# Reordered software pipeline of the DLRM tower: interleaved lookups and transposes, MLP layers issued later, double-buffered pair features

A Trainium2 kernel in raw Bass, reviewed for correctness before it was run.

## The reference

~~~python
import numpy as np
import jax
import jax.numpy as jnp
def _softmax(x, axis=-1):
    return jax.nn.softmax(x, axis=axis)
def _gelu(x):
    return jax.nn.gelu(x, approximate=True)
def _silu(x):
    return jax.nn.silu(x)
def _sigmoid(x):
    return jax.nn.sigmoid(x)
def _layernorm(x, axis=-1, eps=1e-05):
    m = jnp.mean(x, axis=axis, keepdims=True)
    v = jnp.var(x, axis=axis, keepdims=True)
    return (x - m) / jnp.sqrt(v + eps)
def _scatter_add(tgt, idx, src, axis=0):
    return tgt.at[idx].add(src)
def _segment_sum(src, seg, n):
    return jax.ops.segment_sum(src, seg, n)
kernel_name = 'mk_dlrm_tower_d1_rec_r8_31a26a'
def setup_inputs(seed: int=0):
    np.random.seed(seed)
    _w = jnp.asarray
    def _rec_inputs():
        import jax
        import jax.numpy as jnp
        _tk = jax.random.key(seed)
        ids = jnp.stack([jax.random.randint(jax.random.fold_in(_tk, 200 + f), (2048,), 0, v, jnp.int32) for f, v in enumerate([12500, 12500, 1000, 1250, 12500, 12500, 1000, 1000, 1250, 12500, 1000, 125000, 12500, 12500, 1250, 12500, 1000, 12500, 1250, 1000, 1000, 1000, 1000, 1000, 1000, 1000])], axis=1)
        tbl_0 = 0.05 * jax.random.normal(jax.random.fold_in(_tk, 500 + 0), (12500, 128), jnp.float32)
        tbl_1 = 0.05 * jax.random.normal(jax.random.fold_in(_tk, 500 + 1), (12500, 128), jnp.float32)
        tbl_2 = 0.05 * jax.random.normal(jax.random.fold_in(_tk, 500 + 2), (1000, 128), jnp.float32)
        tbl_3 = 0.05 * jax.random.normal(jax.random.fold_in(_tk, 500 + 3), (1250, 128), jnp.float32)
        tbl_4 = 0.05 * jax.random.normal(jax.random.fold_in(_tk, 500 + 4), (12500, 128), jnp.float32)
        tbl_5 = 0.05 * jax.random.normal(jax.random.fold_in(_tk, 500 + 5), (12500, 128), jnp.float32)
        tbl_6 = 0.05 * jax.random.normal(jax.random.fold_in(_tk, 500 + 6), (1000, 128), jnp.float32)
        tbl_7 = 0.05 * jax.random.normal(jax.random.fold_in(_tk, 500 + 7), (1000, 128), jnp.float32)
        tbl_8 = 0.05 * jax.random.normal(jax.random.fold_in(_tk, 500 + 8), (1250, 128), jnp.float32)
        tbl_9 = 0.05 * jax.random.normal(jax.random.fold_in(_tk, 500 + 9), (12500, 128), jnp.float32)
        tbl_10 = 0.05 * jax.random.normal(jax.random.fold_in(_tk, 500 + 10), (1000, 128), jnp.float32)
        tbl_11 = 0.05 * jax.random.normal(jax.random.fold_in(_tk, 500 + 11), (125000, 128), jnp.float32)
        tbl_12 = 0.05 * jax.random.normal(jax.random.fold_in(_tk, 500 + 12), (12500, 128), jnp.float32)
        tbl_13 = 0.05 * jax.random.normal(jax.random.fold_in(_tk, 500 + 13), (12500, 128), jnp.float32)
        tbl_14 = 0.05 * jax.random.normal(jax.random.fold_in(_tk, 500 + 14), (1250, 128), jnp.float32)
        tbl_15 = 0.05 * jax.random.normal(jax.random.fold_in(_tk, 500 + 15), (12500, 128), jnp.float32)
        tbl_16 = 0.05 * jax.random.normal(jax.random.fold_in(_tk, 500 + 16), (1000, 128), jnp.float32)
        tbl_17 = 0.05 * jax.random.normal(jax.random.fold_in(_tk, 500 + 17), (12500, 128), jnp.float32)
        tbl_18 = 0.05 * jax.random.normal(jax.random.fold_in(_tk, 500 + 18), (1250, 128), jnp.float32)
        tbl_19 = 0.05 * jax.random.normal(jax.random.fold_in(_tk, 500 + 19), (1000, 128), jnp.float32)
        tbl_20 = 0.05 * jax.random.normal(jax.random.fold_in(_tk, 500 + 20), (1000, 128), jnp.float32)
        tbl_21 = 0.05 * jax.random.normal(jax.random.fold_in(_tk, 500 + 21), (1000, 128), jnp.float32)
        tbl_22 = 0.05 * jax.random.normal(jax.random.fold_in(_tk, 500 + 22), (1000, 128), jnp.float32)
        tbl_23 = 0.05 * jax.random.normal(jax.random.fold_in(_tk, 500 + 23), (1000, 128), jnp.float32)
        tbl_24 = 0.05 * jax.random.normal(jax.random.fold_in(_tk, 500 + 24), (1000, 128), jnp.float32)
        tbl_25 = 0.05 * jax.random.normal(jax.random.fold_in(_tk, 500 + 25), (1000, 128), jnp.float32)
        _rk = jax.random.fold_in(_tk, 7)
        r_dense = -0.000520686 + 1.00062 * jax.random.normal(jax.random.fold_in(_rk, 101), (2048, 128), jnp.float32)
        W_top1 = 0.0456912 * jax.random.normal(jax.random.fold_in(_tk, 801), (479, 512), jnp.float32)
        W_top2 = 0.0441942 * jax.random.normal(jax.random.fold_in(_tk, 802), (512, 256), jnp.float32)
        W_top3 = 0.0625 * jax.random.normal(jax.random.fold_in(_tk, 803), (256, 1), jnp.float32)
        b_top1 = jnp.zeros((512,), jnp.float32)
        b_top2 = jnp.zeros((256,), jnp.float32)
        return (r_dense, ids, tbl_0, tbl_1, tbl_2, tbl_3, tbl_4, tbl_5, tbl_6, tbl_7, tbl_8, tbl_9, tbl_10, tbl_11, tbl_12, tbl_13, tbl_14, tbl_15, tbl_16, tbl_17, tbl_18, tbl_19, tbl_20, tbl_21, tbl_22, tbl_23, tbl_24, tbl_25, W_top1, b_top1, W_top2, b_top2, W_top3)
    r_dense, ids, tbl_0, tbl_1, tbl_2, tbl_3, tbl_4, tbl_5, tbl_6, tbl_7, tbl_8, tbl_9, tbl_10, tbl_11, tbl_12, tbl_13, tbl_14, tbl_15, tbl_16, tbl_17, tbl_18, tbl_19, tbl_20, tbl_21, tbl_22, tbl_23, tbl_24, tbl_25, W_top1, b_top1, W_top2, b_top2, W_top3 = _rec_inputs()
    def _L0_rec_setup():
        import jax, jax.numpy as jnp
        import numpy as np
        B, NUM_EMBS, D = (2048, 26, 128)
        key = jax.random.key(seed)
        k1, k2 = jax.random.split(key)
        dense = jax.random.normal(k1, (B, D), dtype=jnp.float32)
        embs = jax.random.normal(k2, (B, NUM_EMBS, D), dtype=jnp.float32)
        return {'dense': dense, 'embs': embs}
    _L0_rec_all = _L0_rec_setup()
    _L0_rec_in = {k: v for k, v in _L0_rec_all.items() if k in ()}
    del _L0_rec_all
    return {'r_dense': r_dense, 'ids': ids, 'tbl_0': tbl_0, 'tbl_1': tbl_1, 'tbl_2': tbl_2, 'tbl_3': tbl_3, 'tbl_4': tbl_4, 'tbl_5': tbl_5, 'tbl_6': tbl_6, 'tbl_7': tbl_7, 'tbl_8': tbl_8, 'tbl_9': tbl_9, 'tbl_10': tbl_10, 'tbl_11': tbl_11, 'tbl_12': tbl_12, 'tbl_13': tbl_13, 'tbl_14': tbl_14, 'tbl_15': tbl_15, 'tbl_16': tbl_16, 'tbl_17': tbl_17, 'tbl_18': tbl_18, 'tbl_19': tbl_19, 'tbl_20': tbl_20, 'tbl_21': tbl_21, 'tbl_22': tbl_22, 'tbl_23': tbl_23, 'tbl_24': tbl_24, 'tbl_25': tbl_25, 'W_top1': W_top1, 'b_top1': b_top1, 'W_top2': W_top2, 'b_top2': b_top2, 'W_top3': W_top3}
def reference(r_dense, ids, tbl_0, tbl_1, tbl_2, tbl_3, tbl_4, tbl_5, tbl_6, tbl_7, tbl_8, tbl_9, tbl_10, tbl_11, tbl_12, tbl_13, tbl_14, tbl_15, tbl_16, tbl_17, tbl_18, tbl_19, tbl_20, tbl_21, tbl_22, tbl_23, tbl_24, tbl_25, W_top1, b_top1, W_top2, b_top2, W_top3):
    import jax
    import jax.numpy as jnp
    def _L0_rec_ref(dense, embs):
        import jax, jax.numpy as jnp
        import numpy as np
        B, NUM_EMBS, D = (2048, 26, 128)
        T = jnp.concatenate([dense[:, None, :], embs], axis=1)
        N = T.shape[1]
        Z = jnp.einsum('bnd,bmd->bnm', T, T)
        iu0, iu1 = jnp.triu_indices(N, k=1)
        return Z[:, iu0, iu1]
    e = jnp.stack([tbl_0[ids[:, 0]], tbl_1[ids[:, 1]], tbl_2[ids[:, 2]], tbl_3[ids[:, 3]], tbl_4[ids[:, 4]], tbl_5[ids[:, 5]], tbl_6[ids[:, 6]], tbl_7[ids[:, 7]], tbl_8[ids[:, 8]], tbl_9[ids[:, 9]], tbl_10[ids[:, 10]], tbl_11[ids[:, 11]], tbl_12[ids[:, 12]], tbl_13[ids[:, 13]], tbl_14[ids[:, 14]], tbl_15[ids[:, 15]], tbl_16[ids[:, 16]], tbl_17[ids[:, 17]], tbl_18[ids[:, 18]], tbl_19[ids[:, 19]], tbl_20[ids[:, 20]], tbl_21[ids[:, 21]], tbl_22[ids[:, 22]], tbl_23[ids[:, 23]], tbl_24[ids[:, 24]], tbl_25[ids[:, 25]]], axis=1)
    z = _L0_rec_ref(r_dense, e)
    z = z.reshape(z.shape[0], -1)
    h = jnp.concatenate([z, r_dense], axis=1)
    h = jnp.maximum(h @ W_top1 + b_top1, 0.0)
    h = jnp.maximum(h @ W_top2 + b_top2, 0.0)
    y = h @ W_top3
    return y
_drawn_inputs = setup_inputs
def setup_inputs(seed=0):
    import zlib
    import numpy as np
    out = dict(_drawn_inputs(seed))
    spreads = {'b_top1': (0.0, 0.1), 'b_top2': (0.0, 0.1)}
    factors = {}
    for name, (base, spread) in spreads.items():
        noise = np.random.default_rng([zlib.crc32(name.encode()), seed]).standard_normal(out[name].shape)
        drawn = base * np.exp(spread * noise) if base else spread * noise
        out[name] = jnp.asarray(drawn.astype(out[name].dtype))
    for name, factor in factors.items():
        out[name] = (out[name] * factor).astype(out[name].dtype)
    return out
~~~

## The kernel before

This version passed the check below.

~~~python
from contextlib import ExitStack
import concourse.bass as bass
from concourse import mybir
F32 = mybir.dt.float32
F32R = mybir.dt.float32r
F16 = mybir.dt.float16
I32 = mybir.dt.int32
U32 = mybir.dt.uint32
ALU = mybir.AluOpType
ACT = mybir.ActivationFunctionType
P = 128
ONEHOT = 8
RAWS = 4
MAX_ROUND = 4
LOW_BITS = 12
def plan(table_rows):
    nt = len(table_rows)
    least = min(table_rows)
    small = [f for f in range(nt) if table_rows[f] == least]
    onehot = sorted(small[-(ONEHOT - 1):] + small[:1])
    runs = []
    for n in range(nt + 1):
        if n - 1 in onehot:
            continue
        if runs and runs[-1][-1] == n - 1 and len(runs[-1]) < MAX_ROUND:
            runs[-1].append(n)
        else:
            runs.append([n])
    return onehot, runs
def pair_weight_pieces(nv, half, per_chunk):
    def triu(n, m):
        return n * nv - n * (n + 1) // 2 + m - n - 1
    pieces = []
    for m in range(nv - 1):
        pieces.append((triu(m, m + 1), min(half, nv - 1 - m), m // per_chunk, m % per_chunk * half, 1))
    for n in range(half):
        m = nv - half + n
        while m < nv:
            cnt = min(nv - m, per_chunk - m % per_chunk)
            pieces.append((triu(n, m), cnt, m // per_chunk, m % per_chunk * half + n + nv - m - 1, half - 1))
            m += cnt
    return pieces
def dlrm_tower(nc, r_dense, ids, tables, W1, b1, W2, b2, W3, out):
    B, NT = ids.shape
    D = r_dense.shape[1]
    F1, F2 = W1.shape[1], W2.shape[1]
    NV = NT + 1
    HALF = (NV - 1) // 2
    PAIRS = NV * HALF
    TILES = B // P
    UNITS = TILES // 2
    Q = 2 * P
    NJ, NI = 4, P // 4
    HI = NI // 2
    F1C, F2C = F1 // P, F2 // P
    PC = -(-PAIRS // P)
    MC = NV // PC
    KP = MC * HALF
    WIDE = NV + HALF
    onehot, rounds = plan([t.shape[0] for t in tables])
    NR = len(rounds)
    flat = [n for r in rounds for n in r]
    place = {n: i for i, n in enumerate(flat)}
    V = tables[onehot[0]].shape[0]
    CH = 8
    VP = V // CH
    assert VP * CH == V and VP <= P and V <= 2048 and D == P and UNITS % 2 == 0 and NR % 2 == 1
    assert NV % 2 == 1 and MC * PC == NV and KP <= P and HI * NV <= 512
    w1_pieces = pair_weight_pieces(NV, HALF, MC)
    SHUFFLED = 16 * NJ * PC
    WEIGHTS = 16 * (len(w1_pieces) + 5)
    dots = nc.dram_tensor("dots", (2, NJ, NI * WIDE * Q // NJ), F32, kind="Internal").ap()
    with ExitStack() as ctx:
        def sb(name, shape, dt):
            return ctx.enter_context(nc.sbuf_tensor(name, shape, dt))
        def psum(name, shape, dt):
            return ctx.enter_context(nc.psum_tensor(name, shape, dt))
        def sem(name):
            return ctx.enter_context(nc.semaphore(name))
        T = sb("T", [P, 2, Q, NV], F32)
        tab_hi = sb("tab_hi", [P, ONEHOT, CH, D], F32R)
        tab_lo = sb("tab_lo", [P, ONEHOT, CH, D], F32R)
        hot = sb("hot", [P, 2, CH, Q], F32R)
        rows = sb("rows", [P, 2, len(flat), D], F32)
        gram = sb("gram", [P, NV, Q // NJ], F32)
        pairs = sb("pairs", [P, PC, Q], F32)
        w1 = sb("w1", [P, PC + 1, F1], F32)
        w2 = sb("w2", [P, F1C, F2], F32)
        w3 = sb("w3", [P, F2C], F32)
        bias1 = sb("bias1", [P, F1C], F32)
        bias2 = sb("bias2", [P, F2C], F32)
        h1 = sb("h1", [P, F1C, Q], F32)
        h2 = sb("h2", [P, F2C, 2, P], F32)
        y = sb("y", [P, TILES], F32)
        ids_all = sb("ids_all", [P, TILES, NT], I32)
        ids_hot = sb("ids_hot", [P, ONEHOT * (TILES - 1) + P], F32)
        ids_t = sb("ids_t", [P, UNITS + 1, Q], F16)
        idx = sb("idx", [P, 4, NT], I32)
        ident = sb("ident", [P, P], F32)
        row_no = sb("row_no", [P, CH], F32)
        pick = sb("pick", [P, ONEHOT, P], F16)
        stage = T[:, 1].rearrange("p q n -> p (q n)")
        raw = [stage[:VP, i * CH * D:(i + 1) * CH * D] for i in range(RAWS)]
        top = [stage[:VP, (RAWS + i) * CH * D:(RAWS + i + 1) * CH * D] for i in range(2)]
        look_ps = psum("look_ps", [P, 2, 512], F32)
        ids_ps = psum("ids_ps", [P, 2, 512], F32)
        gram_ps = psum("gram_ps", [P, 2, 512], F32)
        mlp_ps = psum("mlp_ps", [P, 2, 2, Q], F32)
        idx_landed = [sem(f"idx_landed{i}") for i in range(4)]
        dense_landed = [sem(f"dense_landed{i}") for i in range(2)]
        rows_landed = [[sem(f"rows_landed{i}_{r}") for r in range(NR)] for i in range(2)]
        ids_landed = sem("ids_landed")
        raw_landed = [sem(f"raw_landed{i}") for i in range(RAWS)]
        weights_landed = sem("weights_landed")
        dots_stored = sem("dots_stored")
        shuffled = sem("shuffled")
        stored = sem("stored")
        tiles_begun = sem("tiles_begun")
        ident_zero = sem("ident_zero")
        ident_ready = sem("ident_ready")
        pick_zero = sem("pick_zero")
        pick_ready = sem("pick_ready")
        row_no_ready = sem("row_no_ready")
        ids_hot_ready = sem("ids_hot_ready")
        ids_t_zero = sem("ids_t_zero")
        ids_turned = sem("ids_turned")
        ids_t_ready = sem("ids_t_ready")
        top_ready = sem("top_ready")
        hi_ready = sem("hi_ready")
        lo_ready = sem("lo_ready")
        ids_spread = sem("ids_spread")
        hot_ready = sem("hot_ready")
        hot_looked = sem("hot_looked")
        turned = sem("turned")
        look_free = sem("look_free")
        gram_done = sem("gram_done")
        gram_free = sem("gram_free")
        l1_done = sem("l1_done")
        h1_ready = sem("h1_ready")
        l2_done = sem("l2_done")
        h2_ready = sem("h2_ready")
        l3_done = sem("l3_done")
        y_ready = sem("y_ready")
        ids_v = ids.rearrange("(p t) f -> p t f", p=P)
        dense_v = r_dense.rearrange("(p t) d -> p t d", p=P)
        T_tile = [[T[:, par].rearrange("p (j l i) n -> p l n j i", j=NJ, l=2)[:, l] for l in range(2)]
                  for par in range(2)]
        QJ = Q // NJ
        def tile_of(it, a, l):
            return 4 * it + 2 * a + l
        def ids_bank(u):
            banks = [mlp_ps[:, 0].rearrange("p f q -> p (f q)"), mlp_ps[:, 1].rearrange("p f q -> p (f q)"),
                     look_ps[:, 0], look_ps[:, 1]]
            return banks[u // 2][:, u % 2 * Q:(u % 2 + 1) * Q]
        PER_TILE = NR + ONEHOT // 2
        def use_of(it, a, l, i, last=False):
            return ONEHOT + 2 * PER_TILE * (2 * it + a) + (NR if last else PER_TILE) * l + i
        def bank_of(l, i):
            return (PER_TILE * l + i) % 2
        assert ONEHOT % 2 == 0 and (PER_TILE - NR) % 2 == 0
        block = ctx.enter_context(nc.Block())
        @block.sync
        def _(sp):
            def load_idx(it, a, l):
                t, s = tile_of(it, a, l), (2 * a + l) % 4
                sp.dma_start(idx[:, s, :], ids_v[:, bass.ds(t, 1), :].rearrange("p a f -> p (a f)")
                             ).then_inc(idx_landed[s], 16)
            def load_dense(it, a, l):
                t = tile_of(it, a, l)
                sp.dma_start(rows[:, l, place[0], :], dense_v[:, bass.ds(t, 1), :].rearrange("p a d -> p (a d)")
                             ).then_inc(dense_landed[l], 16)
            def load_raw(k):
                if k >= RAWS:
                    sp.wait_ge(lo_ready, k - RAWS + 1)
                sp.dma_start(raw[k % RAWS], tables[onehot[k]].rearrange("(p c) d -> p (c d)", c=CH)
                             ).then_inc(raw_landed[k % RAWS], 16)
            def load_weights():
                for w_row, cnt, c, r, step in w1_pieces:
                    sp.dma_start(w1[r:r + step * (cnt - 1) + 1:step, c, :], W1[w_row:w_row + cnt, :]
                                 ).then_inc(weights_landed, 16)
                sp.dma_start(w1[:, PC, :], W1[PAIRS:PAIRS + D, :]).then_inc(weights_landed, 16)
                sp.dma_start(w2[:], W2.rearrange("(c p) f -> p c f", p=P)).then_inc(weights_landed, 16)
                with nc.allow_non_contiguous_dma(reason="a few hundred words"):
                    sp.dma_start(w3[:], W3.rearrange("(c p) o -> p (c o)", p=P)).then_inc(weights_landed, 16)
                    sp.dma_start(bias1[:], b1.rearrange("(c p) -> p c", p=P)).then_inc(weights_landed, 16)
                    sp.dma_start(bias2[:], b2.rearrange("(c p) -> p c", p=P)).then_inc(weights_landed, 16)
            def unit(it, a, last=False):
                if not last:
                    load_idx(it, a + 1, 0)
                for l in range(2):
                    if not last:
                        sp.wait_ge(turned, 2 * NR + NR * (tile_of(it, a, l) + 1))
                        load_dense(it, a + 1, l)
                        if l == 0:
                            load_idx(it, a + 1, 1)
                sp.wait_ge(gram_free, 2 + 4 * (2 * it + a + 1))
                rows_v = dots[a % 2].rearrange("j (m n i) -> (j m) n i", m=NI, n=WIDE)
                sp.dma_start(rows_v[:, 0:NV, :], gram[:]).then_inc(dots_stored, 16)
                sp.dma_start(rows_v[:, NV:WIDE, :], gram[:, 0:HALF]).then_inc(dots_stored, 16)
                sp.wait_ge(dots_stored, 32 * (2 * it + a + 1))
                for c in range(PC):
                    first, step = MC * c * WIDE + MC * c + 1, WIDE + 1
                    for j in range(NJ):
                        src = dots[a % 2, j, first * QJ:(first + MC * step) * QJ].rearrange("(m x) -> m x", m=MC)
                        sp.dma_start(pairs[0:KP, c, j * QJ:(j + 1) * QJ],
                                     src[:, 0:HALF * QJ].rearrange("m (k i) -> m k i", i=QJ)).then_inc(shuffled, 16)
            load_idx(0, 0, 0)
            sp.dma_start(ids_all[:], ids_v).then_inc(ids_landed, 16)
            load_raw(0)
            load_raw(1)
            load_idx(0, 0, 1)
            load_dense(0, 0, 0)
            load_dense(0, 0, 1)
            for k in range(2, ONEHOT):
                load_raw(k)
            load_weights()
            unit(0, 0)
            with sp.Fori(0, UNITS // 2 - 1) as it:
                unit(it, 1)
                unit(it, 2)
            unit(UNITS // 2 - 1, 1, last=True)
            sp.wait_ge(y_ready, UNITS)
            sp.dma_start(out.rearrange("(p t) o -> p (t o)", p=P), y[:]).then_inc(stored, 16)
            sp.wait_ge(stored, 16)
        @block.gpsimd
        def _(pool):
            nc.gpsimd.memset(ident[:], 0.0).then_inc(ident_zero, 1)
            pool.wait_ge(ident_zero, 1)
            nc.gpsimd.affine_select(out=ident[:], in_=ident[:], compare_op=ALU.not_equal, fill=1.0, base=0,
                                    pattern=[[-1, P]], channel_multiplier=1).then_inc(ident_ready, 1)
            nc.gpsimd.iota(row_no[:], pattern=[[1, CH]], base=0, channel_multiplier=CH,
                           allow_small_or_imprecise_dtypes=True).then_inc(row_no_ready, 1)
            pool.wait_ge(pick_zero, 1)
            nc.gpsimd.affine_select(out=pick[:], in_=pick[:], compare_op=ALU.not_equal, fill=1.0, base=0,
                                    pattern=[[-1, ONEHOT], [0, P]], channel_multiplier=1).then_inc(pick_ready, 1)
            def gather(it, a, l):
                t, s = tile_of(it, a, l), (2 * a + l) % 4
                pool.wait_ge(idx_landed[s], 16 * (it + (2 * a + l) // 4 + 1))
                pool.wait_ge(turned, NR * (t + 1))
                pool.sem_inc(tiles_begun, 1)
                for r in range(NR):
                    for n in rounds[r]:
                        if n == 0:
                            continue
                        pool.indirect_dma_start(
                            rows[:, l, place[n], :], None, tables[n - 1],
                            bass.IndirectOffsetOnAxis(ap=idx[:, s, n - 1:n].bitcast(U32), axis=0),
                        ).then_inc(rows_landed[l][r], 16)
            with pool.Fori(0, UNITS // 2) as it:
                for a in range(2):
                    for l in range(2):
                        gather(it, a, l)
        @block.vector
        def _(dve):
            nc.vector.memset(pick[:], 0.0).then_inc(pick_zero, 1)
            for h in range(2):
                nc.vector.memset(gram_ps[:, h, :], 0.0).then_inc(gram_free, 1)
            nc.vector.memset(ids_t[:], 0.0).then_inc(ids_t_zero, 1)
            nc.vector.memset(ids_hot[:, ONEHOT * TILES:], 0.0).then_inc(ids_hot_ready, 1)
            dve.wait_ge(ids_landed, 16)
            ids_hot_v = ids_hot[:, 0:ONEHOT * TILES].rearrange("p (t k) -> p t k", k=ONEHOT)
            nc.vector.tensor_copy(ids_hot_v[:, :, 0:1], ids_all[:, :, onehot[0]:onehot[0] + 1]).then_inc(ids_hot_ready, 1)
            nc.vector.tensor_copy(ids_hot_v[:, :, 1:], ids_all[:, :, onehot[1]:onehot[-1] + 1]).then_inc(ids_hot_ready, 1)
            def split(k):
                dve.wait_ge(raw_landed[k % RAWS], 16 * (k // RAWS + 1))
                if k >= 2:
                    dve.wait_ge(hi_ready, k - 1)
                nc.vector.tensor_scalar(top[k % 2].bitcast(I32), raw[k % RAWS].bitcast(I32), -(1 << LOW_BITS), None,
                                        ALU.bitwise_and).then_inc(top_ready, 1)
                dve.wait_ge(top_ready, k + 1)
                nc.vector.tensor_tensor(tab_lo[:VP, k].rearrange("p c d -> p (c d)"), raw[k % RAWS], top[k % 2],
                                        ALU.subtract).then_inc(lo_ready, 1)
            def compare(g, k):
                dve.wait_ge(ids_spread, g + 1)
                if not (isinstance(g, int) and g < 2):
                    dve.wait_ge(hot_looked, g - 1)
                nc.vector.tensor_tensor(
                    hot[:VP, k % 2], ids_ps[:VP, k % 2, 0:Q].unsqueeze(1).to_broadcast([VP, CH, Q]),
                    row_no[:VP, :].unsqueeze(2).to_broadcast([VP, CH, Q]), ALU.is_equal).then_inc(hot_ready, 1)
            def gram_out(it, a, l):
                for h in range(2):
                    x = 2 * tile_of(it, a, l) + h
                    dve.wait_ge(gram_done, x + 1)
                    i0 = l * NI + h * HI
                    nc.vector.tensor_copy(
                        gram[:, :, i0:i0 + HI],
                        gram_ps[:, h, 0:HI * NV].rearrange("p (i n) -> p n i", n=NV)).then_inc(gram_free, 1)
            def unit(it, a, last=False):
                g = ONEHOT * (2 * it + a + 1)
                gram_out(it, a, 0)
                if not last:
                    for k in range(2, ONEHOT // 2 + 2):
                        compare(g + k, k)
                gram_out(it, a, 1)
                if not last:
                    for k in range(ONEHOT // 2 + 2, ONEHOT):
                        compare(g + k, k)
            def next_compares(it, a):
                for k in range(2):
                    compare(ONEHOT * (2 * it + a + 1) + k, k)
            dve.wait_ge(row_no_ready, 1)
            split(0)
            compare(0, 0)
            for k in range(1, ONEHOT):
                split(k)
                compare(k, k)
            next_compares(0, 0)
            unit(0, 0)
            with dve.Fori(0, UNITS // 2 - 1) as it:
                next_compares(it, 1)
                unit(it, 1)
                next_compares(it, 2)
                unit(it, 2)
            unit(UNITS // 2 - 1, 1, last=True)
        @block.scalar
        def _(act):
            nc.scalar.nop().then_inc(look_free, 2)
            act.wait_ge(ids_t_zero, 1)
            ids_t_v = ids_t[:].rearrange("p u (j l i) -> p u l j i", j=NJ, l=2)
            for u in range(UNITS):
                act.wait_ge(ids_turned, u // 2 + 1)
                nc.scalar.copy(ids_t_v[0:ONEHOT, u], ids_bank(u)[0:ONEHOT].rearrange("p (l j i) -> p l j i", l=2, j=NJ)
                               ).then_inc(ids_t_ready, 1)
            def hi_out(k):
                act.wait_ge(top_ready, k + 1)
                nc.scalar.copy(tab_hi[:VP, k].rearrange("p c d -> p (c d)"), top[k % 2]).then_inc(hi_ready, 1)
            def hot_out(it, a, k, bank):
                act.wait_ge(hot_looked, ONEHOT * (2 * it + a) + k + 1)
                nc.scalar.copy(T[:, a % 2, :, onehot[k] + 1], look_ps[:, bank, 0:Q]).then_inc(look_free, 1)
            def turn_out(it, a, l):
                for r in range(NR):
                    n, cnt = rounds[r][0], len(rounds[r])
                    act.wait_ge(turned, 2 * NR + NR * tile_of(it, a, l) + r + 1)
                    nc.scalar.copy(T_tile[a % 2][l][:, n:n + cnt],
                                   look_ps[:, bank_of(l, r), 0:cnt * P].rearrange("p (n j i) -> p n j i", n=cnt, j=NJ)
                                   ).then_inc(look_free, 1)
            def h1_out(it, a):
                for f in range(F1C):
                    act.wait_ge(l1_done, F1C // 2 * (2 * it + a) + f // 2 + 1)
                    nc.scalar.activation(h1[:, f], mlp_ps[:, f // 2, f % 2], ACT.Relu, bias=bias1[:, f:f + 1]
                                         ).then_inc(h1_ready, 1)
            def h2_out(it, a):
                act.wait_ge(l2_done, 2 * it + a + 1)
                for f in range(F2C):
                    nc.scalar.activation(h2[:, f].rearrange("p l (j i) -> p j l i", j=NJ),
                                         mlp_ps[:, 0, f].rearrange("p (j l i) -> p j l i", j=NJ, l=2),
                                         ACT.Relu, bias=bias2[:, f:f + 1]
                                         ).then_inc(h2_ready, 1)
            def y_out(it, a):
                act.wait_ge(l3_done, 2 * it + a + 1)
                nc.scalar.copy(y[:, bass.ds(tile_of(it, a, 0), 2)], mlp_ps[:, 1, 0, 0:2]).then_inc(y_ready, 1)
            def unit(it, a, first=False, last=False):
                turn_out(it, a, 0)
                if not first:
                    h1_out(it, a - 1)
                    h2_out(it, a - 1)
                if not last:
                    for k in range(ONEHOT // 2):
                        hot_out(it, a + 1, k, bank_of(0, NR + k))
                if not first:
                    y_out(it, a - 1)
                turn_out(it, a, 1)
                if not last:
                    for k in range(ONEHOT // 2, ONEHOT):
                        hot_out(it, a + 1, k, bank_of(1, NR + k - ONEHOT // 2))
            for k in range(ONEHOT):
                hi_out(k)
                if k >= 1:
                    hot_out(0, 0, k - 1, (k - 1) % 2)
            hot_out(0, 0, ONEHOT - 1, (ONEHOT - 1) % 2)
            act.wait_ge(weights_landed, WEIGHTS)
            unit(0, 0, first=True)
            with act.Fori(0, UNITS // 2 - 1) as it:
                unit(it, 1)
                unit(it, 2)
            end = UNITS // 2 - 1
            unit(end, 1, last=True)
            h1_out(end, 1)
            h2_out(end, 1)
            y_out(end, 1)
        @block.tensor
        def _(pe):
            nc.tensor.nop().then_inc(turned, 2 * NR)
            def spread(it, a, k):
                pe.matmul(ids_ps[:, k % 2, 0:Q], pick[:, k], ids_t[:, unit_no(it, a)], start=True, stop=True
                          ).then_inc(ids_spread, 1)
            def unit_no(it, a):
                return 2 * it + a
            def lookup(it, a, k, use, bank, prologue=False):
                g = ONEHOT * (2 * it + a) + k
                pe.wait_ge(hot_ready, g + 1)
                if k + 2 < ONEHOT:
                    spread(it, a, k + 2)
                else:
                    spread(it, a + 1, k + 2 - ONEHOT)
                if prologue:
                    pe.wait_ge(hi_ready, k + 1)
                    pe.wait_ge(lo_ready, k + 1)
                pe.wait_ge(look_free, use + 1)
                for c in range(CH):
                    for half, w in enumerate((tab_hi, tab_lo)):
                        mm = pe.matmul(look_ps[:, bank, 0:Q], w[:VP, k, c], hot[:VP, k % 2, c],
                                       start=(c == 0 and half == 0), stop=(c == CH - 1 and half == 1))
                mm.then_inc(hot_looked, 1)
            def turn(it, a, l, last=False):
                use = 2 * it + a + 1
                pe.wait_ge(dense_landed[l], 16 * use)
                for r in range(NR):
                    pe.wait_ge(rows_landed[l][r], 16 * (len(rounds[r]) - (0 in rounds[r])) * use)
                    pe.wait_ge(look_free, use_of(it, a, l, r, last) + 1)
                    for i, n in enumerate(rounds[r]):
                        mm = pe.transpose(look_ps[:, bank_of(l, r), i * P:(i + 1) * P], rows[:, l, place[n], :], ident[:])
                    mm.then_inc(turned, 1)
            def products(it, a, l, last=False):
                t = tile_of(it, a, l)
                pe.wait_ge(look_free, 2 + use_of(it, a, l, NR, last))
                for h in range(2):
                    pe.wait_ge(gram_free, 2 * t + h + 1)
                    for i in range(HI):
                        for j in range(NJ):
                            q = (j * 2 + l) * NI + h * HI + i
                            mm = pe.matmul(gram_ps[32 * j:32 * j + NV, h, i * NV:(i + 1) * NV],
                                           T[:, a % 2, q, :], T[:, a % 2, q, 0:NV], start=True, stop=True)
                    mm.then_inc(gram_done, 1)
            def layer1(it, a):
                pe.wait_ge(shuffled, SHUFFLED * (2 * it + a + 1))
                for f in range(F1C):
                    for c in range(PC + 1):
                        kk = P if c == PC else KP
                        rhs = T[:, a % 2, :, 0] if c == PC else pairs[:kk, c]
                        mm = pe.matmul(mlp_ps[:, f // 2, f % 2], w1[:kk, c, f * P:(f + 1) * P], rhs,
                                       start=(c == 0), stop=(c == PC))
                    if f % 2:
                        mm.then_inc(l1_done, 1)
            def layer2(it, a):
                for f in range(F2C):
                    for c in range(F1C):
                        if f == 0:
                            pe.wait_ge(h1_ready, F1C * (2 * it + a) + (c + 1 if c >= 2 else 2))
                        mm = pe.matmul(mlp_ps[:, 0, f], w2[:, c, f * P:(f + 1) * P], h1[:, c],
                                       start=(c == 0), stop=(c == F1C - 1))
                mm.then_inc(l2_done, 1)
            def layer3(it, a):
                pe.wait_ge(h2_ready, F2C * (2 * it + a + 1))
                for l in range(2):
                    for c in range(F2C):
                        mm = pe.matmul(mlp_ps[:, 1, 0, l:l + 1], h2[:, c, l], w3[:, c:c + 1],
                                       start=(c == 0), stop=(c == F2C - 1))
                mm.then_inc(l3_done, 1)
            def unit(it, a, first=False, last=False):
                turn(it, a, 0, last)
                if not first:
                    layer1(it, a - 1)
                products(it, a, 0, last)
                if not first:
                    layer2(it, a - 1)
                if not last:
                    for k in range(ONEHOT // 2):
                        lookup(it, a + 1, k, use_of(it, a, 0, NR + k), bank_of(0, NR + k))
                if not first:
                    layer3(it, a - 1)
                turn(it, a, 1, last)
                products(it, a, 1, last)
                if not last:
                    for k in range(ONEHOT // 2, ONEHOT):
                        i = NR + k - ONEHOT // 2
                        lookup(it, a + 1, k, use_of(it, a, 1, i), bank_of(1, i))
            pe.wait_ge(ident_ready, 1)
            pe.wait_ge(ids_hot_ready, 3)
            for t in range(TILES):
                mm = pe.transpose(ids_bank(t // 2)[:, (t % 2) * P:(t % 2 + 1) * P],
                                  ids_hot[:, t * ONEHOT:t * ONEHOT + P], ident[:])
                if t % 4 == 3:
                    mm.then_inc(ids_turned, 1)
            pe.wait_ge(pick_ready, 1)
            pe.wait_ge(ids_t_ready, UNITS)
            spread(0, 0, 0)
            spread(0, 0, 1)
            for k in range(ONEHOT):
                lookup(0, 0, k, k, k % 2, prologue=True)
            pe.wait_ge(weights_landed, WEIGHTS)
            unit(0, 0, first=True)
            with pe.Fori(0, UNITS // 2 - 1) as it:
                unit(it, 1)
                unit(it, 2)
            end = UNITS // 2 - 1
            unit(end, 1, last=True)
            layer1(end, 1)
            layer2(end, 1)
            layer3(end, 1)
_INS = ['r_dense', 'ids'] + [f'tbl_{i}' for i in range(26)] + ['W_top1', 'b_top1', 'W_top2', 'b_top2', 'W_top3']
def kernel(**inputs):
    import numpy as _np
    import concourse.bacc as _bacc
    from concourse import mybir as _mybir
    from concourse.bass_utils import run_bass_kernel_spmd as _run
    nc = _bacc.Bacc("TRN2", target_bir_lowering=False, num_devices=1)
    arrays, args = {}, []
    for name in _INS:
        a = _np.ascontiguousarray(inputs[name])
        arrays[f"in_{name}_dram"] = a
        args.append(nc.dram_tensor(f"in_{name}_dram", a.shape, _mybir.dt.from_np(a.dtype), kind="ExternalInput").ap())
    out = nc.dram_tensor("out_0_dram", (inputs['r_dense'].shape[0], 1), _mybir.dt.float32, kind="ExternalOutput").ap()
    dlrm_tower(nc, args[0], args[1], args[2:28], *args[28:33], out)
    r = _run(nc, [arrays], core_ids=[0])
    return r.results[0]["out_0_dram"]
~~~

## The change

The change interleaves one-hot lookups with the embedding transposes so that the tensor engine always has ready work while the scalar engine evacuates `look_ps`. Explicit sequences (`START`, `FIRST`, `ORDER`, `LAST`) give each use of the two lookup banks its number and bank. The MLP of the previous unit moves later in each unit, so the DRAM shuffle of pair products has longer to land. `pairs` therefore gets two slots, and the vector engine waits on `dots_stored` before reusing `gram`. The weight wait moves to the first MLP layer, and the last two units' MLPs run back to back at the end.

~~~diff
--- before.py
+++ after.py
@@ -82,9 +82,9 @@
         tab_lo = sb("tab_lo", [P, ONEHOT, CH, D], F32R)
         hot = sb("hot", [P, 2, CH, Q], F32R)
         rows = sb("rows", [P, 2, len(flat), D], F32)
         gram = sb("gram", [P, NV, Q // NJ], F32)
-        pairs = sb("pairs", [P, PC, Q], F32)
+        pairs = sb("pairs", [P, 2, PC, Q], F32)
         w1 = sb("w1", [P, PC + 1, F1], F32)
         w2 = sb("w2", [P, F1C, F2], F32)
         w3 = sb("w3", [P, F2C], F32)
         bias1 = sb("bias1", [P, F1C], F32)
@@ -151,14 +151,27 @@
         def ids_bank(u):
             banks = [mlp_ps[:, 0].rearrange("p f q -> p (f q)"), mlp_ps[:, 1].rearrange("p f q -> p (f q)"),
                      look_ps[:, 0], look_ps[:, 1]]
             return banks[u // 2][:, u % 2 * Q:(u % 2 + 1) * Q]
-        PER_TILE = NR + ONEHOT // 2
-        def use_of(it, a, l, i, last=False):
-            return ONEHOT + 2 * PER_TILE * (2 * it + a) + (NR if last else PER_TILE) * l + i
-        def bank_of(l, i):
-            return (PER_TILE * l + i) % 2
-        assert ONEHOT % 2 == 0 and (PER_TILE - NR) % 2 == 0
+        turns = [[("turn", l, r) for r in range(NR)] for l in range(2)]
+        looks = [("look", k) for k in range(ONEHOT)]
+        EARLY = ONEHOT // 2
+        STEP0 = ONEHOT // 2 + 1
+        START = looks[:EARLY] + turns[0] + looks[EARLY:]
+        FIRST = looks[:STEP0] + turns[1][:2] + [looks[STEP0]] + turns[1][2:4] + [looks[STEP0 + 1]] + turns[1][4:] \
+            + looks[STEP0 + 2:]
+        ORDER = turns[0][:2] + [looks[0]] + turns[0][2:4] + [looks[1]] + turns[0][4:] + looks[2:STEP0] \
+            + FIRST[STEP0:]
+        LAST = turns[0] + turns[1]
+        assert len(START) + len(FIRST) == ONEHOT + len(ORDER) and len(ORDER) % 2 == 0 and ONEHOT % 2 == 0
+        def use_of(it, a, key, order):
+            if order is START:
+                return START.index(key)
+            if order is FIRST:
+                return len(START) + FIRST.index(key)
+            return ONEHOT + len(ORDER) * (2 * it + a) + order.index(key)
+        def bank_of(key, order):
+            return use_of(0, 0, key, order) % 2
         block = ctx.enter_context(nc.Block())
         @block.sync
         def _(sp):
             def load_idx(it, a, l):
@@ -201,9 +214,9 @@
                 for c in range(PC):
                     first, step = MC * c * WIDE + MC * c + 1, WIDE + 1
                     for j in range(NJ):
                         src = dots[a % 2, j, first * QJ:(first + MC * step) * QJ].rearrange("(m x) -> m x", m=MC)
-                        sp.dma_start(pairs[0:KP, c, j * QJ:(j + 1) * QJ],
+                        sp.dma_start(pairs[0:KP, a % 2, c, j * QJ:(j + 1) * QJ],
                                      src[:, 0:HALF * QJ].rearrange("m (k i) -> m k i", i=QJ)).then_inc(shuffled, 16)
             load_idx(0, 0, 0)
             sp.dma_start(ids_all[:], ids_v).then_inc(ids_landed, 16)
             load_raw(0)
@@ -277,40 +290,39 @@
                 nc.vector.tensor_tensor(
                     hot[:VP, k % 2], ids_ps[:VP, k % 2, 0:Q].unsqueeze(1).to_broadcast([VP, CH, Q]),
                     row_no[:VP, :].unsqueeze(2).to_broadcast([VP, CH, Q]), ALU.is_equal).then_inc(hot_ready, 1)
             def gram_out(it, a, l):
+                if l == 0 and not (isinstance(it, int) and (it, a) == (0, 0)):
+                    dve.wait_ge(dots_stored, 32 * (2 * it + a))
                 for h in range(2):
-                    x = 2 * tile_of(it, a, l) + h
-                    dve.wait_ge(gram_done, x + 1)
+                    dve.wait_ge(gram_done, 2 * tile_of(it, a, l) + h + 1)
                     i0 = l * NI + h * HI
                     nc.vector.tensor_copy(
                         gram[:, :, i0:i0 + HI],
                         gram_ps[:, h, 0:HI * NV].rearrange("p (i n) -> p n i", n=NV)).then_inc(gram_free, 1)
             def unit(it, a, last=False):
                 g = ONEHOT * (2 * it + a + 1)
+                if not last:
+                    for k in range(2, STEP0):
+                        compare(g + k, k)
                 gram_out(it, a, 0)
                 if not last:
-                    for k in range(2, ONEHOT // 2 + 2):
+                    for k in range(STEP0, ONEHOT + 2):
                         compare(g + k, k)
                 gram_out(it, a, 1)
-                if not last:
-                    for k in range(ONEHOT // 2 + 2, ONEHOT):
-                        compare(g + k, k)
-            def next_compares(it, a):
-                for k in range(2):
-                    compare(ONEHOT * (2 * it + a + 1) + k, k)
+            split(0)
+            split(1)
             dve.wait_ge(row_no_ready, 1)
-            split(0)
             compare(0, 0)
-            for k in range(1, ONEHOT):
+            compare(1, 1)
+            for k in range(2, ONEHOT):
                 split(k)
                 compare(k, k)
-            next_compares(0, 0)
+            compare(ONEHOT, 0)
+            compare(ONEHOT + 1, 1)
             unit(0, 0)
             with dve.Fori(0, UNITS // 2 - 1) as it:
-                next_compares(it, 1)
                 unit(it, 1)
-                next_compares(it, 2)
                 unit(it, 2)
             unit(UNITS // 2 - 1, 1, last=True)
         @block.scalar
         def _(act):
@@ -323,19 +335,21 @@
                                ).then_inc(ids_t_ready, 1)
             def hi_out(k):
                 act.wait_ge(top_ready, k + 1)
                 nc.scalar.copy(tab_hi[:VP, k].rearrange("p c d -> p (c d)"), top[k % 2]).then_inc(hi_ready, 1)
-            def hot_out(it, a, k, bank):
+            def hot_out(it, a, k, order):
                 act.wait_ge(hot_looked, ONEHOT * (2 * it + a) + k + 1)
-                nc.scalar.copy(T[:, a % 2, :, onehot[k] + 1], look_ps[:, bank, 0:Q]).then_inc(look_free, 1)
-            def turn_out(it, a, l):
-                for r in range(NR):
+                nc.scalar.copy(T[:, a % 2, :, onehot[k] + 1], look_ps[:, bank_of(("look", k), order), 0:Q]
+                               ).then_inc(look_free, 1)
+            def turn_out(it, a, l, first_round, end_round, order):
+                for r in range(first_round, end_round):
                     n, cnt = rounds[r][0], len(rounds[r])
                     act.wait_ge(turned, 2 * NR + NR * tile_of(it, a, l) + r + 1)
                     nc.scalar.copy(T_tile[a % 2][l][:, n:n + cnt],
-                                   look_ps[:, bank_of(l, r), 0:cnt * P].rearrange("p (n j i) -> p n j i", n=cnt, j=NJ)
-                                   ).then_inc(look_free, 1)
+                                   look_ps[:, bank_of(("turn", l, r), order), 0:cnt * P].rearrange(
+                                       "p (n j i) -> p n j i", n=cnt, j=NJ)).then_inc(look_free, 1)
             def h1_out(it, a):
+                act.wait_ge(weights_landed, WEIGHTS)
                 for f in range(F1C):
                     act.wait_ge(l1_done, F1C // 2 * (2 * it + a) + f // 2 + 1)
                     nc.scalar.activation(h1[:, f], mlp_ps[:, f // 2, f % 2], ACT.Relu, bias=bias1[:, f:f + 1]
                                          ).then_inc(h1_ready, 1)
@@ -348,34 +362,46 @@
                                          ).then_inc(h2_ready, 1)
             def y_out(it, a):
                 act.wait_ge(l3_done, 2 * it + a + 1)
                 nc.scalar.copy(y[:, bass.ds(tile_of(it, a, 0), 2)], mlp_ps[:, 1, 0, 0:2]).then_inc(y_ready, 1)
-            def unit(it, a, first=False, last=False):
-                turn_out(it, a, 0)
-                if not first:
+            def unit(it, a, order):
+                if order is ORDER:
+                    turn_out(it, a, 0, 0, 2, order)
+                    hot_out(it, a + 1, 0, order)
+                    turn_out(it, a, 0, 2, 4, order)
+                    hot_out(it, a + 1, 1, order)
+                    turn_out(it, a, 0, 4, NR, order)
+                for k in range(2 if order is ORDER else 0, STEP0):
+                    hot_out(it, a + 1, k, order)
+                turn_out(it, a, 1, 0, 2, order)
+                hot_out(it, a + 1, STEP0, order)
+                turn_out(it, a, 1, 2, 4, order)
+                hot_out(it, a + 1, STEP0 + 1, order)
+                turn_out(it, a, 1, 4, NR, order)
+                if order is ORDER:
                     h1_out(it, a - 1)
+                for k in range(STEP0 + 2, ONEHOT):
+                    hot_out(it, a + 1, k, order)
+                if order is ORDER:
                     h2_out(it, a - 1)
-                if not last:
-                    for k in range(ONEHOT // 2):
-                        hot_out(it, a + 1, k, bank_of(0, NR + k))
-                if not first:
                     y_out(it, a - 1)
-                turn_out(it, a, 1)
-                if not last:
-                    for k in range(ONEHOT // 2, ONEHOT):
-                        hot_out(it, a + 1, k, bank_of(1, NR + k - ONEHOT // 2))
             for k in range(ONEHOT):
                 hi_out(k)
                 if k >= 1:
-                    hot_out(0, 0, k - 1, (k - 1) % 2)
-            hot_out(0, 0, ONEHOT - 1, (ONEHOT - 1) % 2)
-            act.wait_ge(weights_landed, WEIGHTS)
-            unit(0, 0, first=True)
+                    hot_out(0, 0, k - 1, START)
+                if k == EARLY:
+                    turn_out(0, 0, 0, 0, NR, START)
+            hot_out(0, 0, ONEHOT - 1, START)
+            unit(0, 0, FIRST)
             with act.Fori(0, UNITS // 2 - 1) as it:
-                unit(it, 1)
-                unit(it, 2)
+                unit(it, 1, ORDER)
+                unit(it, 2, ORDER)
             end = UNITS // 2 - 1
-            unit(end, 1, last=True)
+            for l in range(2):
+                turn_out(end, 1, l, 0, NR, LAST)
+            h1_out(end, 0)
+            h2_out(end, 0)
+            y_out(end, 0)
             h1_out(end, 1)
             h2_out(end, 1)
             y_out(end, 1)
         @block.tensor
@@ -385,36 +411,38 @@
                 pe.matmul(ids_ps[:, k % 2, 0:Q], pick[:, k], ids_t[:, unit_no(it, a)], start=True, stop=True
                           ).then_inc(ids_spread, 1)
             def unit_no(it, a):
                 return 2 * it + a
-            def lookup(it, a, k, use, bank, prologue=False):
+            def lookup(it, a, k, order, users):
                 g = ONEHOT * (2 * it + a) + k
                 pe.wait_ge(hot_ready, g + 1)
                 if k + 2 < ONEHOT:
                     spread(it, a, k + 2)
                 else:
                     spread(it, a + 1, k + 2 - ONEHOT)
-                if prologue:
+                if order is START:
                     pe.wait_ge(hi_ready, k + 1)
                     pe.wait_ge(lo_ready, k + 1)
-                pe.wait_ge(look_free, use + 1)
+                pe.wait_ge(look_free, use_of(*users, ("look", k), order) + 1)
                 for c in range(CH):
                     for half, w in enumerate((tab_hi, tab_lo)):
-                        mm = pe.matmul(look_ps[:, bank, 0:Q], w[:VP, k, c], hot[:VP, k % 2, c],
+                        mm = pe.matmul(look_ps[:, bank_of(("look", k), order), 0:Q], w[:VP, k, c], hot[:VP, k % 2, c],
                                        start=(c == 0 and half == 0), stop=(c == CH - 1 and half == 1))
                 mm.then_inc(hot_looked, 1)
-            def turn(it, a, l, last=False):
+            def turn(it, a, l, first_round, end_round, order):
                 use = 2 * it + a + 1
-                pe.wait_ge(dense_landed[l], 16 * use)
-                for r in range(NR):
+                for r in range(first_round, end_round):
+                    if 0 in rounds[r]:
+                        pe.wait_ge(dense_landed[l], 16 * use)
                     pe.wait_ge(rows_landed[l][r], 16 * (len(rounds[r]) - (0 in rounds[r])) * use)
-                    pe.wait_ge(look_free, use_of(it, a, l, r, last) + 1)
+                    pe.wait_ge(look_free, use_of(it, a, ("turn", l, r), order) + 1)
+                    bank = bank_of(("turn", l, r), order)
                     for i, n in enumerate(rounds[r]):
-                        mm = pe.transpose(look_ps[:, bank_of(l, r), i * P:(i + 1) * P], rows[:, l, place[n], :], ident[:])
+                        mm = pe.transpose(look_ps[:, bank, i * P:(i + 1) * P], rows[:, l, place[n], :], ident[:])
                     mm.then_inc(turned, 1)
-            def products(it, a, l, last=False):
+            def products(it, a, l, last_use, order):
                 t = tile_of(it, a, l)
-                pe.wait_ge(look_free, 2 + use_of(it, a, l, NR, last))
+                pe.wait_ge(look_free, 2 + use_of(it, a, last_use, order) + 1)
                 for h in range(2):
                     pe.wait_ge(gram_free, 2 * t + h + 1)
                     for i in range(HI):
                         for j in range(NJ):
@@ -422,13 +450,14 @@
                             mm = pe.matmul(gram_ps[32 * j:32 * j + NV, h, i * NV:(i + 1) * NV],
                                            T[:, a % 2, q, :], T[:, a % 2, q, 0:NV], start=True, stop=True)
                     mm.then_inc(gram_done, 1)
             def layer1(it, a):
+                pe.wait_ge(weights_landed, WEIGHTS)
                 pe.wait_ge(shuffled, SHUFFLED * (2 * it + a + 1))
                 for f in range(F1C):
                     for c in range(PC + 1):
                         kk = P if c == PC else KP
-                        rhs = T[:, a % 2, :, 0] if c == PC else pairs[:kk, c]
+                        rhs = T[:, a % 2, :, 0] if c == PC else pairs[:kk, a % 2, c]
                         mm = pe.matmul(mlp_ps[:, f // 2, f % 2], w1[:kk, c, f * P:(f + 1) * P], rhs,
                                        start=(c == 0), stop=(c == PC))
                     if f % 2:
                         mm.then_inc(l1_done, 1)
@@ -446,26 +475,39 @@
                     for c in range(F2C):
                         mm = pe.matmul(mlp_ps[:, 1, 0, l:l + 1], h2[:, c, l], w3[:, c:c + 1],
                                        start=(c == 0), stop=(c == F2C - 1))
                 mm.then_inc(l3_done, 1)
-            def unit(it, a, first=False, last=False):
-                turn(it, a, 0, last)
-                if not first:
+            def unit(it, a, order):
+                def look(k):
+                    lookup(it, a + 1, k, order, (it, a))
+                if order is ORDER:
+                    turn(it, a, 0, 0, 2, order)
+                    look(0)
+                    turn(it, a, 0, 2, 4, order)
+                    look(1)
+                    turn(it, a, 0, 4, NR, order)
+                    look(2)
+                    products(it, a, 0, turns[0][-1], order)
+                else:
+                    products(it, a, 0, START[-1], START)
+                    for k in range(3):
+                        look(k)
+                for k in range(3, STEP0):
+                    look(k)
+                turn(it, a, 1, 0, 2, order)
+                look(STEP0)
+                turn(it, a, 1, 2, 4, order)
+                look(STEP0 + 1)
+                turn(it, a, 1, 4, NR, order)
+                if order is ORDER:
                     layer1(it, a - 1)
-                products(it, a, 0, last)
-                if not first:
+                for k in range(STEP0 + 2, ONEHOT):
+                    look(k)
+                if order is ORDER:
                     layer2(it, a - 1)
-                if not last:
-                    for k in range(ONEHOT // 2):
-                        lookup(it, a + 1, k, use_of(it, a, 0, NR + k), bank_of(0, NR + k))
-                if not first:
+                products(it, a, 1, turns[1][-1], order)
+                if order is ORDER:
                     layer3(it, a - 1)
-                turn(it, a, 1, last)
-                products(it, a, 1, last)
-                if not last:
-                    for k in range(ONEHOT // 2, ONEHOT):
-                        i = NR + k - ONEHOT // 2
-                        lookup(it, a + 1, k, use_of(it, a, 1, i), bank_of(1, i))
             pe.wait_ge(ident_ready, 1)
             pe.wait_ge(ids_hot_ready, 3)
             for t in range(TILES):
                 mm = pe.transpose(ids_bank(t // 2)[:, (t % 2) * P:(t % 2 + 1) * P],
@@ -476,19 +518,23 @@
             pe.wait_ge(ids_t_ready, UNITS)
             spread(0, 0, 0)
             spread(0, 0, 1)
             for k in range(ONEHOT):
-                lookup(0, 0, k, k, k % 2, prologue=True)
-            pe.wait_ge(weights_landed, WEIGHTS)
-            unit(0, 0, first=True)
+                if k == EARLY:
+                    turn(0, 0, 0, 0, NR, START)
+                lookup(0, 0, k, START, (0, 0))
+            unit(0, 0, FIRST)
             with pe.Fori(0, UNITS // 2 - 1) as it:
-                unit(it, 1)
-                unit(it, 2)
+                unit(it, 1, ORDER)
+                unit(it, 2, ORDER)
             end = UNITS // 2 - 1
-            unit(end, 1, last=True)
-            layer1(end, 1)
-            layer2(end, 1)
-            layer3(end, 1)
+            for l in range(2):
+                turn(end, 1, l, 0, NR, LAST)
+                products(end, 1, l, turns[l][-1], LAST)
+            for a in range(2):
+                layer1(end, a)
+                layer2(end, a)
+                layer3(end, a)
 _INS = ['r_dense', 'ids'] + [f'tbl_{i}' for i in range(26)] + ['W_top1', 'b_top1', 'W_top2', 'b_top2', 'W_top3']
 def kernel(**inputs):
     import numpy as _np
     import concourse.bacc as _bacc
~~~

## The check

The check is the build for the chip, then a run in the instruction-level simulator with its race detector on. The run must end, and the outputs must be finite and agree with the reference within bounds. The ways it can end:

A. it passes
B. a data race: two accesses to the same memory (SBUF, PSUM or DRAM) that nothing orders, a PSUM bank conflict among them
C. a semaphore race: a wait that different increments can meet, or an increment or clear that is not ordered with a wait and can change what the wait sees
D. deadlock or hang: instructions wait on each other for ever, whether the build finds the cycle, the simulator stops, or the run times out
E. NaN or inf turns up in an output or on the way
F. wrong values: finite, but they differ from the reference by more than the check allows
G. a read of memory that was never written or still holds another tile's data, or an access out of bounds
H. the build refuses the kernel: no space, an operand or instruction that the hardware rules do not allow, or a check of the builder such as low-precision accumulation
I. the chip stops the program with an error

## The review, before the run

Constants: NR=5, ONEHOT=8, EARLY=4, STEP0=5, UNITS=8, SHUFFLED=192. Unit u means `2*it+a`.

**Lookup banks: safe.** START and FIRST have 13 uses each and ORDER has 18, so 26 = 8+18. Unit 1 starts at use 26 and unit 7 at 134, both even, so bank parity holds. PE and ACT issue sequences match all four lists. Waiting for `look_free >= use+1` leaves exactly two banks in flight.

**Compares: safe.** Unit 6 now also compares g=64 and 65. They need `ids_spread` 66 and `hot_looked` 64. PE supplies 2+64 spreads and 64 lookups, and `ids_t` slot 8 is zeroed. Look 7 precedes `products(..., 1)`, so there is no cycle with `gram_out`.

**Prologue: safe.** `hi_out(4)` precedes the early `turn_out`, and split 6 needs only `hi_ready` 5. The staging area in `T[:, 1]` is overwritten only after PE has waited for `lo_ready` 8.

**gram and dots: safe.** DVE waits for `dots_stored >= 32*u` before overwriting `gram`. The store of unit u follows `products(u, 1)`, which follows `layer1(u-1)` in the loop. For unit 7, `layer1` of unit 5 is already past.

**T column 0: safe.** `layer1(u-1)` reads column 0 while `hot_out(u+1)` writes columns 3 and 20..26 of the same plane. The bytes interleave but are disjoint.

**SBUF:** about 194 KiB per partition, which fits. Numerics are unchanged.

**The tail deserves the least trust.** Inside the loop, `layer1(u-1)` precedes `products(u, 1)`, so shuffle u cannot start until PE has waited for shuffle u-1. The last unit reverses this. PE issues both `products(end, 1, l, turns[l][-1], LAST)` calls and only then `layer1(end, 0)`.

*Semaphore `shuffled`.* `layer1(end, 0)` waits for 192*7=1344, meant to be met by shuffle 6. SP issues shuffle 7 after `gram_free >= 34` and `dots_stored >= 256`. Neither counts shuffle 6's increments, and SP never waits on `shuffled`.

Twelve DMAs of unit 6 and twelve of unit 7 therefore increment one semaphore with no wait of SP's on it between them, so the check can take unit 7's increments to meet the 1344 wait. The Trainium skill's "DMA: Bandwidth & Descriptors" page says that completions on one queue are not FIFO, and that two in-flight DMAs sharing a semaphore can satisfy a count early. Two slots in `pairs` protect the destination, not the count. The old tail had `layer1(6)` ahead of the last products, which ordered it. Two `shuffled` semaphores chosen by `a % 2` would repair this.

*PSUM `mlp_ps[:, 1]`.* After `layer3(end, 0)`, PE goes straight to `layer1(end, 1)`. Its f=2 output overwrites `mlp_ps[:, 1, 0]`. ACT's `y_out(end, 0)` reads `mlp_ps[:, 1, 0, 0:2]` once `l3_done` reaches 7.

PE's only waits in between are `weights_landed` and `shuffled >= 1536`, and neither descends from `y_out`. PE never waits on `y_ready`. In the loop, the `look_free` wait in `products(u+1, 0)` covers this, because ACT's `turn_out` follows `y_out`; the tail has no such wait. Bank 0 is safe, since `layer3` waits for `h2_ready`. This is a second, real fault: an unordered PSUM read and write in one bank. A wait for `y_ready >= 7` before `layer1(end, 1)` would order it.

**Which comes first.** PE passes the f=2 write only after `shuffled >= 1536`, so all of shuffle 7's ambiguous increments come earlier in the run. A detector that treats DMA completions as unordered reports the semaphore first. One that treats the SP queue as FIFO reports the PSUM race instead. Values in a simulated run would probably still be right, because `y_out` is short and shuffle 6 has a long head start.

Chances: A 3, B 42, C 50, D 2, E 0, F 1, G 1, H 1, I 0.
Forecast: C.

## The result

The version failed with a semaphore race.

~~~text
SemaphoreRace: SP (I-272) increments semaphore 123:shuffled from 1344 to 1360 and is not ordered after PE (I-3432)'s wait for it >= 1344, which can be met by SP (I-254) (incremented it to 1168), SP (I-255) (incremented it to 1184), SP (I-256) (incremented it to 1200), SP (I-257) (incremented it to 1216), SP (I-258) (incremented it to 1232), SP (I-259) (incremented it to 1248), SP (I-260) (incremented it to 1264), SP (I-261) (incremented it to 1280), SP (I-262) (incremented it to 1296), SP (I-263) (incremented it to 1312), SP (I-264) (incremented it to 1328), SP (I-265) (incremented it to 1344) and also by SP (I-255) (incremented it to 1184), SP (I-256) (incremented it to 1200), SP (I-257) (incremented it to 1216), SP (I-258) (incremented it to 1232), SP (I-259) (incremented it to 1248), SP (I-260) (incremented it to 1264), SP (I-261) (incremented it to 1280), SP (I-262) (incremented it to 1296), SP (I-263) (incremented it to 1312), SP (I-264) (incremented it to 1328), SP (I-265) (incremented it to 1344) and this update: on hardware the wait may pass after either.
~~~

## The repair

A later version passed the same check. Against the failing version:

~~~diff
--- before.py
+++ after.py
@@ -113,7 +113,7 @@
         raw_landed = [sem(f"raw_landed{i}") for i in range(RAWS)]
         weights_landed = sem("weights_landed")
         dots_stored = sem("dots_stored")
-        shuffled = sem("shuffled")
+        shuffled = [sem(f"shuffled{i}") for i in range(2)]
         stored = sem("stored")
         tiles_begun = sem("tiles_begun")
         ident_zero = sem("ident_zero")
@@ -216,7 +216,8 @@
                     for j in range(NJ):
                         src = dots[a % 2, j, first * QJ:(first + MC * step) * QJ].rearrange("(m x) -> m x", m=MC)
                         sp.dma_start(pairs[0:KP, a % 2, c, j * QJ:(j + 1) * QJ],
-                                     src[:, 0:HALF * QJ].rearrange("m (k i) -> m k i", i=QJ)).then_inc(shuffled, 16)
+                                     src[:, 0:HALF * QJ].rearrange("m (k i) -> m k i", i=QJ)
+                                     ).then_inc(shuffled[a % 2], 16)
             load_idx(0, 0, 0)
             sp.dma_start(ids_all[:], ids_v).then_inc(ids_landed, 16)
             load_raw(0)
@@ -452,7 +453,7 @@
                     mm.then_inc(gram_done, 1)
             def layer1(it, a):
                 pe.wait_ge(weights_landed, WEIGHTS)
-                pe.wait_ge(shuffled, SHUFFLED * (2 * it + a + 1))
+                pe.wait_ge(shuffled[a % 2], SHUFFLED * (it + a // 2 + 1))
                 for f in range(F1C):
                     for c in range(PC + 1):
                         kk = P if c == PC else KP
@@ -531,6 +532,8 @@
                 turn(end, 1, l, 0, NR, LAST)
                 products(end, 1, l, turns[l][-1], LAST)
             for a in range(2):
+                if a == 1:
+                    pe.wait_ge(y_ready, UNITS - 1)
                 layer1(end, a)
                 layer2(end, a)
                 layer3(end, a)
~~~

## Which parts matter

Each of these was run through the same check:

- only the part of the repair at lines 534 to 534 (from `layer1(end, a)`) of the failing version: failed with a semaphore race, as before
- the repair without its part at lines 534 to 534 (from `layer1(end, a)`) of the failing version: failed with a data race ("PsumBankConflict: PSUM bank conflict (core 0): PE WRITE(mlp_ps) and the earlier Activation READ(mlp_ps) both use PSUM bank 7, partitions 0-31, and nothing orders them: the earlier instruction is Activation instruction #209 and engine PE is only synchronized with Activation instructions through #208. Two engines may not access one 2048-byte PSUM bank within the same 32-partition quadrant at the same time, reads included and whether or not their bytes overlap (here partitions 0-127 on Activation and 0-127 on PE): the bank is one single-ported RAM per parti")

## Why

**The fault.** The new tail is at the end of the PE program. PE first runs both `products(end, 1, l, turns[l][-1], LAST)`, and only afterwards the loop that calls `layer1(end, 0)` and `layer1(end, 1)`. All shuffles of all units increment the one semaphore `shuffled`.

`SHUFFLED` is 16·4·3 = 192, twelve DMAs per unit. `layer1(end, 0)` is unit 6 and waits for `shuffled` ≥ 192·7 = 1344. Before unit 6 the count is 1152. The message fits: SP I-254 to I-265 take it from 1152 to 1344 and are the twelve DMAs of unit 6. I-272 takes it from 1344 to 1360 and is the first DMA of unit 7.

SP issues unit 7's shuffle after `sp.wait_ge(gram_free, 34)` and `sp.wait_ge(dots_stored, 256)`, with the numbers filled in. These follow from the products and the two row stores of unit 7. SP never waits on `shuffled`, and PE gives `gram_done` for unit 7 before it reaches the 1344 wait. So no wait of SP's on `shuffled` comes between the twelve DMAs of unit 6 and those of unit 7, and the tool does not take unit 7's increments as ordered after those of unit 6 or after PE's 1344 wait.

The tool's second set is I-255 to I-265 plus I-272: eleven plus one increments of 16, again 192. That set leaves out I-254. I-254 fills `pairs[0:KP, 0, 0, 0:QJ]`, which `layer1` of unit 6 reads. The second slot of `pairs` keeps unit 7 from overwriting unit 6's data, but it does nothing for the count.

Inside the loop this cannot happen. `layer1(it, a - 1)` comes before `products(it, a, 1, ...)`, so PE has passed the wait for shuffle u-1 before SP can issue shuffle u. The old tail ran `unit(end, 1, last=True)`, which had the same order.

**The repair.** `shuffled` becomes two semaphores. The DMA increments `shuffled[a % 2]`, and the wait becomes `pe.wait_ge(shuffled[a % 2], SHUFFLED * (it + a // 2 + 1))`. Units 0, 2, 4 and 6 share one semaphore, and units 1, 3, 5 and 7 the other. In the tail both waits are 768, which is four units of 192, so no increment of unit 7 can help unit 6's wait. Between two shuffles of one parity lies a PE wait for the earlier one. This is a cure, since each wait now counts only its own unit's DMAs and those of earlier units of the same parity, which PE has already waited for.

**The other line.** `pe.wait_ge(y_ready, UNITS - 1)` has no part in the reported race: alone, it left the semaphore race as before. It mends a second fault of the same tail. Without it, the run with the split semaphores failed with a PSUM bank conflict on bank 7, between a PE write and an earlier Activation read of `mlp_ps`.

Bank 7 is `mlp_ps[:, 1]`. `y_out(end, 0)` reads it after `layer3(end, 0)`, and `layer1(end, 1)` overwrites it at f = 2 with no wait that follows from `y_out`. PE was synchronized through Activation #208 and the read is #209. That fits the last `h2_out` activation, which `layer3` waits for, followed by the `y_out` copy.

**Not settled.** No run shows whether a wrong value was ever computed. Putting `layer1(end, 0)` back before the last products might remove the first fault as well; not run.

## On a chip

A count shared like this can do harm: the Trainium skill's "DMA: Bandwidth & Descriptors" page says that DMAs on one queue need not complete in order and that two in-flight DMAs on one semaphore can let a wait pass early, with stale reads seen on trn2. Here `layer1` of unit 6 would then multiply part of an older unit's `pairs` slot and give wrong outputs without an error. By the code it needs a unit 6 shuffle still in flight when unit 7's are issued, which is only after two more stores from the same queue have landed. The same page says that a semaphore increment lands only after every earlier write of its DMA engine, so if those 128-partition stores run on every engine that the shuffles use, the shuffles have landed by then and harm is unlikely (not run on a chip).

## The review in hindsight

The review named the fault and chose its letter. The deciding step was to compare the tail with the loop: "Inside the loop, `layer1(u-1)` precedes `products(u, 1)`", while "The last unit reverses this." It then checked that SP's waits for shuffle 7 do not count shuffle 6's increments and that "SP never waits on `shuffled`". The tool's message shows the same wait value, 1344, and DMAs of the same two units.

The second fault it named, `layer1(end, 1)` overwriting the bank that `y_out(end, 0)` reads, was confirmed when the repair was run without the `y_ready` wait. Both of its proposed fixes are the ones the repair made.

It left open whether the detector takes the SP queue as ordered, and so stayed close between B and C. The message settles that for this check: it does not take issue order on SP as ordering the completions. No real flaw in the argument.

## What to carry to other kernels

When a pipeline's last stage is moved, check the epilogue apart from the loop: the order that kept only one batch of DMAs in flight per semaphore may hold in the loop and be gone in the tail. A second buffer slot keeps a later batch from overwriting the data but does not protect the count, so give each slot in flight its own semaphore, and check that a slot's earlier batch has been waited for before its next one is issued. For a PSUM bank used again in an unrolled tail, find the wait that follows from its last reader; in the loop that order may have come from an unrelated wait.
